# Two routed expert feed-forward passes around a decayed binding attention layer

A Trainium2 kernel in raw Bass, and a series of changes to it. Each change is traced through the code, then its result is given.

The kernel runs five instruction streams by hand-placed semaphores over 4096 tokens in eight groups of four 128-token tiles. In each of two feed-forward passes it normalizes the tokens, picks one of eight experts per token, scatters rows by indirect DMA into per-expert regions of `dispatched`, and builds tables that map 39 blocks of 128 rows to experts. The Tensor engine then transposes each block, multiplies it by the gate and up weights that the Scalar engine copied into the ring `wgu`, and after `silu` and `mul` by the down weights. The Vector engine evacuates each result into `ey`, the GPSIMD queue scatters it to `returned`, and it is read back and added to `xres` at half weight beside a shared expert. Between the passes, a decayed scan and one mixing matmul per tile form the attention step.

## The inputs

The reference program's inputs, by name, type and shape:

~~~text
L0_attn_x: float32 [16, 256, 128]
L0_attn_bind_key: float32 [128]
L0_attn_unbind_key: float32 [128]
L0_attn_gate: float32 [1]
L0_attn_decay: float32 []
L0_ffn_up: float32 [8, 256, 128]
L0_ffn_gate: float32 [8, 256, 128]
L0_ffn_down: float32 [8, 128, 256]
L0_ffn_router: float32 [8, 128]
L0_ffn_w_up_s: float32 [256, 128]
L0_ffn_w_gate_s: float32 [256, 128]
L0_ffn_w_down_s: float32 [128, 256]
~~~

## The kernel

This version passes the check below.

~~~python
from contextlib import ExitStack
import concourse.bass as bass
from concourse import mybir
ALU = mybir.AluOpType
ACT = mybir.ActivationFunctionType
AX = mybir.AxisListType
F32 = mybir.dt.float32
BF16 = mybir.dt.bfloat16
I32 = mybir.dt.int32
P = 128
C = 128
E = 8
SHARED = E
H = 256
HH = H // P
B, T = 16, 256
N = B * T
NT = N // P
TPG = 4
G = NT // TPG
GC = TPG * P
ROW = C + 4
CAP = N + P
X_LOADS = ((0, 1), (1, 2), (2, 4), (4, G))
AHEAD = 3
NB = NT + E - 1
NBL = NB + 1
BU = 8
PAIRS = NBL // 2
LOADS = NBL // BU
WR = 4
AHEAD_UP = 3
DUMP = N + E * P
PADS_SP = 5
EPS = 1e-05
DOWN = HH
SHARED_PARTS = [(0, 0)] + [part for g in range(G) for part in ((g, 1), (g + 1, 0), (g, DOWN)) if part[0] < G]
PER_STEP = 2
EARLY = PER_STEP * (G - 1)
LATE = EARLY + 5
ROUTE_STEPS = 7
RSTD_STEPS = 2
N_CONST = 9
N_TABLE_CONST = 5 + BU
def build(nc, x_in, gu_in, dn_in, router_in, bind_in, unbind_in, gate_in, decay_in, out):
    x_dram = x_in.rearrange("b t c -> (b t) c").rearrange("(i p) c -> p i c", p=P)
    out_dram = out.rearrange("b t c -> (b t) c").rearrange("(i p) c -> p i c", p=P)
    dispatched = nc.dram_tensor("dispatched", [E * CAP, ROW], F32, kind="Internal")
    returned = nc.dram_tensor("returned", [DUMP * (E + 1), C], F32, kind="Internal")
    returned_tiles = returned[0:N, :].rearrange("(i p) c -> p i c", p=P)
    with ExitStack() as ctx:
        def sb(name, shape, dt=F32):
            return ctx.enter_context(nc.sbuf_tensor(name, shape, dt))
        def sem(name):
            return ctx.enter_context(nc.semaphore(name))
        gu = sb("gu", [P, E + 1, 2 * H])
        dn = sb("dn", [P, E + 1, HH, C])
        routerT = sb("routerT", [P, E])
        ident = sb("ident", [P, P])
        before = sb("before", [P, P], BF16)
        ones = sb("ones", [P, P], BF16)
        region = sb("region", [P, E], BF16)
        prefer = sb("prefer", [P, TPG * E])
        pad_base = sb("pad_base", [P, E])
        upto = sb("upto", [P, E, E])
        block_no = sb("block_no", [P, NBL])
        block_dump = sb("block_dump", [P, NBL])
        minus_half = sb("minus_half", [P, TPG])
        minus_one = sb("minus_one", [P, TPG])
        pads = sb("pads", [P, E, ROW])
        hank_b = sb("hank_b", [P, P])
        hank_u = sb("hank_u", [P, P])
        mix = sb("mix", [P, C])
        gate = sb("gate", [P, 1])
        decay = sb("decay", [P, 2])
        keep = sb("keep", [P, GC])
        xres = sb("xres", [P, NT, C])
        xn = sb("xn", [P, NT, ROW])
        xa = sb("xa", [P, 2 * TPG, C])
        xnT = sb("xnT", [P, G, GC])
        scanned = sb("scanned", [P, 2, GC])
        st = {k: sb("st_" + k, [P, TPG, 6]) for k in "fa"}
        mv = {k: sb("mv_" + k, [P, NT, 2]) for k in "fa"}
        var = {k: sb("var_" + k, [P, NT]) for k in "fa"}
        minus_mean = {k: sb("minus_mean_" + k, [P, NT]) for k in "fa"}
        scale = {k: sb("scale_" + k, [P, NT]) for k in "fa"}
        shift = {k: sb("shift_" + k, [P, NT]) for k in "fa"}
        scale_more = sb("scale_more", [P, NT])
        top = sb("top", [P, TPG])
        cand = sb("cand", [P, TPG, E])
        first = sb("first", [P, TPG])
        chosen = sb("chosen", [P, 2, TPG + 1, E], BF16)
        place = sb("place", [P, TPG, E])
        slot = sb("slot", [P, NT], I32)
        pad_row = sb("pad_row", [P, E], I32)
        n_up = sb("n_up", [P, E], I32)
        n_blk = sb("n_blk", [P, E], I32)
        blk = sb("blk", [P, E])
        blk_upto = sb("blk_upto", [P, E, E])
        blk_end = sb("blk_end", [P, E])
        last_blk = sb("last_blk", [P, 1])
        real_blk = sb("real_blk", [P, NBL])
        past = sb("past", [P, NBL, E])
        past_n = sb("past_n", [P, NBL, E])
        blk_exp = sb("blk_exp", [P, NBL])
        blk_from = sb("blk_from", [P, NBL])
        unused = sb("unused", [P, E])
        to_replica = sb("to_replica", [P, NBL], I32)
        digit = sb("digit", [P, BU])
        packed = sb("packed", [P, LOADS, BU])
        tab_exp = sb("tab_exp", [P, LOADS], I32)
        tab_row = sb("tab_row", [P, NBL], I32)
        sg = sb("sg", [P, HH, GC])
        hs = sb("hs", [P, 2, HH, GC])
        xs = sb("xs", [P, NBL, ROW])
        token = sb("token", [P, NBL], I32)
        xsT = sb("xsT", [P, 2, 2, P])
        eg = sb("eg", [P, WR, H])
        eh = sb("eh", [P, WR, H])
        wgu = sb("wgu", [P, WR, 2 * H])
        ey = sb("ey", [P, NBL, C])
        back = ey
        bank = [ctx.enter_context(nc.psum_tensor(f"bank{i}", [P, GC], F32)) for i in range(8)]
        tp = {"f": bank[0], "a": bank[1]}
        rt = bank[2]
        o_ps = bank[3]
        g_ps, u_ps = [bank[4], bank[6]], [bank[5], bank[7]]
        LOG, RANK, TOT = slice(0, TPG * E), slice(TPG * E, 2 * TPG * E), slice(2 * TPG * E, (2 * TPG + 1) * E)
        const_made = sem("const_made")
        table_const = sem("table_const")
        const_chain = sem("const_chain")
        x_in = [sem(f"x_in{i}") for i in range(len(X_LOADS))]
        router_ready, small_in = sem("router_ready"), sem("small_in")
        shared_in, experts_in = sem("shared_in"), sem("experts_in")
        tanh_done, mix_raw = sem("tanh_done"), sem("mix_raw")
        setup = sem("setup")
        bn_done = {k: sem("bn_done_" + k) for k in "fa"}
        stats = {k: sem("stats_" + k) for k in "fa"}
        rstd_done = {k: sem("rstd_done_" + k) for k in "fa"}
        normed = {k: sem("normed_" + k) for k in "fa"}
        turned = {k: sem("turned_" + k) for k in "fa"}
        xnT_ready = sem("xnT_ready")
        logits = sem("logits")
        route = sem("route")
        ranked = sem("ranked")
        slotted = sem("slotted")
        sent = sem("sent")
        gu_done = sem("gu_done")
        silu_done, mult_done = sem("silu_done"), sem("mult_done")
        down_done, half_done = sem("down_done"), sem("half_done")
        totals = sem("totals")
        pads_at = sem("pads_at")
        tabs, table_ready = sem("tabs"), sem("table_ready")
        pad_sent = sem("pad_sent")
        back_in = [sem(f"back_in{k}") for k in range(G)]
        x1_done = sem("x1_done")
        scan_done, mixed = sem("scan_done"), sem("mixed")
        selfed, x2_done = sem("selfed"), sem("x2_done")
        blk_in = [sem(f"blk_in{b}") for b in range(NBL)]
        blk_out = sem("blk_out")
        blk_tok = sem("blk_tok")
        blk_turn, blk_xT = sem("blk_turn"), sem("blk_xT")
        blk_wgu = sem("blk_wgu")
        blk_gu, blk_silu, blk_mul = sem("blk_gu"), sem("blk_silu"), sem("blk_mul")
        blk_dn, blk_y = sem("blk_dn"), sem("blk_y")
        x3_done, stored = sem("x3_done"), sem("stored")
        block = ctx.enter_context(nc.Block())
        def tiles(buf, k):
            return buf[:, k * TPG:(k + 1) * TPG, :]
        def cols(buf, k):
            return buf[:, k * TPG:(k + 1) * TPG]
        def tile(buf, i):
            return buf[:, bass.ds(i, 1), :].rearrange("p a c -> p (a c)")
        def by_tile(ap):
            return ap.rearrange("p (t e) -> p t e", t=TPG)
        def valid(k):
            return 0 <= k < G
        def steps(body, ahead):
            for k in range(-ahead, G):
                body(k)
        def parts_at(k, i):
            return SHARED_PARTS[PER_STEP * (k - 1) + i:][:1] if 1 <= k < G else []
        def parts_done(last, down):
            return sum((part == DOWN) == down for g, part in SHARED_PARTS[:last])
        def expert_of(digits, b):
            return digits >> 3 * (b % BU) & E - 1
        def y_of(b):
            return bank[2 + b % 2][:, 0:C]
        def load_digits(eng, i):
            return eng.value_load(tab_exp[0:1, i:i + 1], min_val=0, max_val=E ** BU - 1)
        def send_pads(eng, experts):
            for e in experts:
                row = eng.value_load(pad_row[0:1, e:e + 1], min_val=0, max_val=E * CAP - P)
                eng.dma_start(dispatched[bass.ds(row, P), :], pads[:, e, :]).then_inc(pad_sent, 16)
        def wait_pos(eng, s, value):
            if value > 0:
                eng.wait_ge(s, value)
        @block.sync
        def _(sp):
            def load_x(i):
                lo, hi = X_LOADS[i]
                sp.dma_start(xres[:, lo * TPG:hi * TPG, :], x_dram[:, lo * TPG:hi * TPG, :]).then_inc(x_in[i], 16)
            load_x(0)
            load_x(1)
            sp.dma_start(routerT[:], router_in).then_inc(router_ready, 16)
            sp.dma_start(gu[:, SHARED, :], gu_in[:, SHARED, :]).then_inc(shared_in, 16)
            sp.dma_start(dn[:, SHARED, :, :], dn_in[:, SHARED, :, :]).then_inc(shared_in, 16)
            load_x(2)
            for key, hank in ((bind_in, hank_b), (unbind_in, hank_u)):
                windows = bass.AP(key.tensor, 0, [[1, P], [1, P]])
                sp.dma_start(hank[:], windows).then_inc(small_in, 16)
            sp.dma_start(gate[:], gate_in.partition_broadcast(P)).then_inc(small_in, 16)
            sp.dma_start(decay[:, 0:1], decay_in.partition_broadcast(P)).then_inc(small_in, 16)
            load_x(3)
            sp.dma_start(gu[:, 0:E, :], gu_in[:, 0:E, :]).then_inc(experts_in, 16)
            sp.dma_start(dn[:, 0:E, :, :], dn_in[:, 0:E, :, :]).then_inc(experts_in, 16)
            def block_row(b):
                return sp.value_load(tab_row[0:1, b:b + 1], min_val=0, max_val=E * CAP - P)
            sp.wait_ge(table_const, N_TABLE_CONST)
            for f in range(2):
                sp.wait_ge(pads_at, f + 1)
                send_pads(sp, range(0, PADS_SP))
                sp.wait_ge(table_ready, f + 1)
                rows = [block_row(b) for b in range(2)]
                sp.wait_ge(pad_sent, 16 * E * (f + 1))
                sp.wait_ge(sent, 16 * NT * (f + 1))
                for b in range(NBL):
                    row = rows[b] if b < 2 else block_row(b)
                    sp.dma_start(xs[:, b, :], dispatched[bass.ds(row, P), :]).then_inc(blk_in[b], 16)
                sp.wait_ge(blk_out, 16 * NB * (f + 1))
                for k in range(G):
                    sp.dma_start(tiles(back, k),
                                 returned_tiles[:, k * TPG:(k + 1) * TPG, :]).then_inc(back_in[k], 16)
            sp.wait_ge(stored, 16 * G)
        @block.gpsimd
        def _(pool):
            chained = [0]
            small = dict(allow_small_or_imprecise_dtypes=True)
            def chain(ins):
                chained[0] += 1
                ins.then_inc(const_chain, 1)
                pool.wait_ge(const_chain, chained[0])
            chain(nc.gpsimd.memset(ident[:], 0.0))
            nc.gpsimd.affine_select(out=ident[:], in_=ident[:], compare_op=ALU.not_equal, fill=1.0, base=0,
                                    pattern=[[-1, P]], channel_multiplier=1).then_inc(const_made, 1)
            nc.gpsimd.memset(minus_half[:], -0.5).then_inc(const_made, 1)
            nc.gpsimd.memset(minus_one[:], -1.0).then_inc(const_made, 1)
            nc.gpsimd.iota(xn[:, :, C:C + 1].bitcast(I32), [[P, NT], [0, 1]], base=0, channel_multiplier=1,
                           **small).then_inc(const_made, 1)
            last_row = pool.to_reg(E * CAP - 1)
            last_back = pool.to_reg(DUMP * (E + 1) - 1)
            def rstd(kind, n, k):
                s = rstd_done[kind]
                pool.wait_ge(stats[kind], n + 1)
                sc = cols(scale[kind], k)
                nc.gpsimd.tensor_tensor(sc, cols(var[kind], k), minus_half[:], ALU.pow).then_inc(s, 1)
                pool.wait_ge(s, n * RSTD_STEPS + 1)
                if kind == "a":
                    nc.gpsimd.tensor_tensor(cols(scale_more, k), sc, minus_one[:], ALU.subtract)
                nc.gpsimd.tensor_tensor(cols(shift[kind], k), sc, cols(minus_mean[kind], k),
                                        ALU.mult).then_inc(s, 1)
            def scatter(f, k):
                pool.wait_ge(slotted, f * G + k + 1)
                for i in range(k * TPG, (k + 1) * TPG):
                    nc.gpsimd.indirect_dma_start(
                        dispatched[:, :], bass.IndirectOffsetOnAxis(slot[:, i:i + 1], 0),
                        xn[:, i, :], None, bounds_check=last_row).then_inc(sent, 16)
            def first_ffn(k):
                if valid(k + AHEAD):
                    rstd("f", k + AHEAD, k + AHEAD)
                if valid(k):
                    scatter(0, k)
            def middle(k):
                if valid(k + 4):
                    rstd("a", k + 4, k + 4)
                if valid(k + 2):
                    rstd("f", G + k + 2, k + 2)
                if valid(k):
                    scatter(1, k)
            def experts(f):
                def tokens(pair):
                    pool.wait_ge(blk_turn, f * PAIRS + pair + 1)
                    two = slice(2 * pair, 2 * pair + 2)
                    nc.gpsimd.tensor_tensor(token[:, two], xs[:, two, C].bitcast(I32), to_replica[:, two],
                                            ALU.add).then_inc(blk_tok, 1)
                def send(b):
                    pool.wait_ge(blk_tok, f * PAIRS + b // 2 + 1)
                    pool.wait_ge(blk_y, f * NB + b + 1)
                    nc.gpsimd.indirect_dma_start(
                        returned[:, :], bass.IndirectOffsetOnAxis(token[:, b:b + 1], 0),
                        ey[:, b, :], None, bounds_check=last_back).then_inc(blk_out, 16)
                pool.wait_ge(table_ready, f + 1)
                tokens(0)
                for b in range(NB):
                    if b % 2 == 0 and b + 2 < NBL:
                        tokens(b // 2 + 1)
                    send(b)
            pool.wait_ge(const_made, 3)
            first_ffn(-AHEAD)
            nc.gpsimd.memset(xn[:, :, C + 1:ROW], 0.0).then_inc(const_made, 1)
            chain(nc.gpsimd.memset(ones[:], 1.0))
            nc.gpsimd.affine_select(out=before[:], in_=ones[:], compare_op=ALU.is_gt, fill=0.0, base=0,
                                    pattern=[[1, P]], channel_multiplier=-1).then_inc(const_made, 1)
            nc.gpsimd.iota(by_tile(prefer[:]), [[0, TPG], [-1, E]], base=E, channel_multiplier=0,
                           **small).then_inc(const_made, 1)
            nc.gpsimd.iota(region[:], [[CAP // P, E]], base=0, channel_multiplier=0, **small).then_inc(const_made, 1)
            nc.gpsimd.memset(chosen[:, 0, TPG, :], 0.0).then_inc(const_made, 1)
            for k in range(1 - AHEAD, 1):
                first_ffn(k)
            nc.gpsimd.iota(pad_base[:], [[CAP, E]], base=0, channel_multiplier=0, **small).then_inc(table_const, 1)
            nc.gpsimd.iota(block_no[:], [[1, NBL]], base=0, channel_multiplier=0, **small).then_inc(table_const, 1)
            nc.gpsimd.iota(block_dump[:], [[DUMP, NBL]], base=0, channel_multiplier=0,
                           **small).then_inc(table_const, 1)
            for u in range(BU):
                nc.gpsimd.memset(digit[:, u:u + 1], float(E ** u)).then_inc(table_const, 1)
            chain(nc.gpsimd.memset(upto[:], 1.0))
            nc.gpsimd.affine_select(out=upto[:], in_=upto[:], compare_op=ALU.is_ge, fill=0.0, base=0,
                                    pattern=[[1, E], [-1, E]], channel_multiplier=0).then_inc(table_const, 1)
            chain(nc.gpsimd.memset(pads[:], 0.0))
            nc.gpsimd.iota(pads[:, :, C:C + 1].bitcast(I32), [[P, E], [0, 1]], base=N, channel_multiplier=1,
                           **small).then_inc(table_const, 1)
            for k in range(1, G):
                first_ffn(k)
            experts(0)
            steps(middle, 4)
            experts(1)
        @block.scalar
        def _(act):
            def norm(kind, n, k, dst, at):
                act.wait_ge(rstd_done[kind], (n + 1) * RSTD_STEPS)
                for t in range(TPG):
                    i = k * TPG + t
                    nc.scalar.activation(dst[:, at * TPG + t, 0:C], xres[:, i, :], ACT.Identity,
                                         bias=shift[kind][:, i:i + 1],
                                         scale=scale[kind][:, i:i + 1]).then_inc(normed[kind], 1)
            def add_self(k):
                act.wait_ge(normed["a"], (k + 1) * TPG)
                for i in range(k * TPG, (k + 1) * TPG):
                    last = nc.scalar.activation(xres[:, i, :], xres[:, i, :], ACT.Identity,
                                                bias=shift["a"][:, i:i + 1], scale=scale_more[:, i:i + 1])
                last.then_inc(selfed, 1)
            def evac_rows(n):
                act.wait_ge(turned["f"], n + 1)
                wait_pos(act, gu_done, (n - G + 1) * HH)
                nc.scalar.activation(xnT[:, n % G, :], tp["f"][:], ACT.Copy).then_inc(xnT_ready, 1)
            def shared(f, g, part):
                if part < HH:
                    silu_half(f * G + g, part)
            def silu_half(n, h):
                act.wait_ge(gu_done, n * HH + h + 1)
                wait_pos(act, mult_done, (n - 1) * HH + h + 1)
                nc.scalar.activation(sg[:, h, :], g_ps[h][:], ACT.Silu).then_inc(silu_done, 1)
            def front(f, k):
                n = f * G + k
                if valid(k):
                    evac_rows(n)
                if f == 1 and valid(k + 2):
                    add_self(k + 2)
                if valid(k + 1):
                    norm("f", n + 1, k + 1, xn, k + 1)
                for g, part in parts_at(k, 0):
                    shared(f, g, part)
                if f == 1 and valid(k + 3):
                    wait_pos(act, turned["a"], k + 2)
                    norm("a", k + 3, k + 3, xa, (k + 3) % 2)
                for g, part in parts_at(k, 1):
                    shared(f, g, part)
                if k == G - 1:
                    act.wait_ge(pads_at, f + 1)
                    send_pads(act, range(PADS_SP, E))
            digits = [None]
            def copy_up(b):
                if b % BU == 0:
                    digits[0] = load_digits(act, b // BU)
                nc.scalar.activation(wgu[:, b % WR, :], tile(gu, expert_of(digits[0], b)),
                                     ACT.Copy).then_inc(blk_wgu, 1)
            def before_experts(f):
                for g, part in SHARED_PARTS[EARLY:LATE - 1]:
                    shared(f, g, part)
                wait_pos(act, blk_gu, f * NB)
                act.wait_ge(experts_in, 16 * 2)
                act.wait_ge(table_ready, f + 1)
                for b in range(AHEAD_UP):
                    copy_up(b)
                shared(f, *SHARED_PARTS[LATE - 1])
            def experts(f):
                def evac_pair(pair):
                    act.wait_ge(blk_turn, f * PAIRS + pair + 1)
                    nc.scalar.activation(xsT[:, pair % 2, :, :],
                                         bank[pair % 2][:, 0:2 * P].rearrange("p (s c) -> p s c", s=2),
                                         ACT.Copy).then_inc(blk_xT, 1)
                def silu(b):
                    act.wait_ge(blk_gu, f * NB + b + 1)
                    nc.scalar.activation(eg[:, b % WR, :], bank[4 + b % WR][:, 0:H], ACT.Silu).then_inc(blk_silu, 1)
                evac_pair(0)
                silu(0)
                for b in range(NB):
                    if b + 1 < NB:
                        silu(b + 1)
                    if b == 0:
                        evac_pair(1)
                    if b + AHEAD_UP < NB:
                        copy_up(b + AHEAD_UP)
                    if b % 2 and b + 3 < NBL:
                        evac_pair((b + 3) // 2)
            def first_ffn(k):
                front(0, k)
                if k == 0:
                    act.wait_ge(small_in, 16 * 4)
                    nc.scalar.activation(decay[:, 1:2], decay[:, 0:1], ACT.Tanh, scale=0.5).then_inc(tanh_done, 1)
            nc.scalar.preload_act_table(ACT.Silu)
            steps(first_ffn, 1)
            before_experts(0)
            experts(0)
            for g, part in SHARED_PARTS[LATE:]:
                shared(0, g, part)
            steps(lambda k: front(1, k), 3)
            before_experts(1)
            experts(1)
            for g, part in SHARED_PARTS[LATE:]:
                shared(1, g, part)
            for k in range(G):
                act.wait_ge(x3_done, k + 1)
                act.dma_start(out_dram[:, k * TPG:(k + 1) * TPG, :], tiles(xres, k)).then_inc(stored, 16)
        @block.vector
        def _(dve):
            def stats_of(kind, n, k):
                wait_pos(dve, stats[kind], n)
                for t in range(TPG):
                    moments(kind, k, t)
                aggregate(kind, n, k)
            def moments(kind, k, t):
                nc.vector.bn_stats(st[kind][:, t, :], xres[:, k * TPG + t, :]).then_inc(bn_done[kind], 1)
            def aggregate(kind, n, k):
                done, m = bn_done[kind], tiles(mv[kind], k)
                dve.wait_ge(done, n * (TPG + 1) + TPG)
                for t in range(TPG):
                    last = nc.vector.bn_aggr(m[:, t, :], st[kind][:, t, :])
                last.then_inc(done, 1)
                dve.wait_ge(done, (n + 1) * (TPG + 1))
                nc.vector.tensor_scalar(cols(var[kind], k), m[:, :, 1], EPS, None, ALU.add)
                nc.vector.tensor_scalar(cols(minus_mean[kind], k), m[:, :, 0], -1.0, None,
                                        ALU.mult).then_inc(stats[kind], 1)
            def add_half(k, what, done):
                nc.vector.scalar_tensor_tensor(out=tiles(xres, k), in0=what, scalar=0.5, in1=tiles(xres, k),
                                               op0=ALU.mult, op1=ALU.add).then_inc(done, 1)
            def add_back(f, k, done):
                dve.wait_ge(back_in[k], 16 * (f + 1))
                dve.wait_ge(half_done, f * G + k + 1)
                add_half(k, tiles(back, k), done)
            def scan(k):
                dve.wait_ge(turned["a"], k + 1)
                wait_pos(dve, mixed, k - 1)
                nc.vector.tensor_tensor_scan(scanned[:, k % 2, :], keep[:], tp["a"][:], 0.0, ALU.mult,
                                             ALU.add).then_inc(scan_done, 1)
            def add_retrieved(k):
                dve.wait_ge(mixed, k + 1)
                dve.wait_ge(selfed, k + 1)
                nc.vector.tensor_tensor(tiles(xres, k), by_tile(tp["a"][:]), tiles(xres, k),
                                        ALU.add).then_inc(x2_done, 1)
                dve.wait_ge(x2_done, k + 1)
            def shared(f, g, part):
                if part < HH:
                    mult(f * G + g, part)
                else:
                    add_shared(f * G + g, g)
            def mult(n, h):
                dve.wait_ge(silu_done, n * HH + h + 1)
                wait_pos(dve, down_done, n - 1)
                nc.vector.tensor_tensor(hs[:, n % 2, h, :], sg[:, h, :], u_ps[h][:], ALU.mult).then_inc(mult_done, 1)
            def add_shared(n, k):
                dve.wait_ge(down_done, n + 1)
                add_half(k, by_tile(o_ps[:]), half_done)
            def choose(n, q, kind, m, k):
                step = [0]
                def link(ins):
                    step[0] += 1
                    ins.then_inc(route, 1)
                    if valid(k) and step[0] <= TPG:
                        moments(kind, k, step[0] - 1)
                    dve.wait_ge(route, n * ROUTE_STEPS + step[0])
                lg, pr, one = by_tile(rt[:, LOG]), by_tile(prefer[:]), chosen[:, q, 0:TPG, :]
                dve.wait_ge(logits, n + 1)
                wait_pos(dve, route, n * ROUTE_STEPS)
                if valid(k):
                    wait_pos(dve, stats[kind], m)
                link(nc.vector.tensor_reduce(top[:], lg, AX.X, ALU.max))
                link(nc.vector.tensor_tensor(cand[:], lg, top[:].unsqueeze(2).to_broadcast([P, TPG, E]), ALU.is_ge))
                link(nc.vector.tensor_tensor(cand[:], cand[:], pr, ALU.mult))
                link(nc.vector.tensor_reduce(first[:], cand[:], AX.X, ALU.max))
                link(nc.vector.tensor_tensor(one, pr, first[:].unsqueeze(2).to_broadcast([P, TPG, E]), ALU.is_equal))
                with nc.allow_low_precision("whole numbers up to NT"):
                    nc.vector.tensor_reduce(chosen[:, 1 - q, TPG, :], chosen[:, q, :, :].rearrange("p t e -> p e t"),
                                            AX.X, ALU.add).then_inc(route, 1)
                if valid(k):
                    aggregate(kind, m, k)
            def place_rows(n, k, q):
                dve.wait_ge(ranked, n + 1)
                wait_pos(dve, slotted, n)
                nc.vector.tensor_tensor(place[:], by_tile(rt[:, RANK]), chosen[:, q, 0:TPG, :],
                                        ALU.mult).then_inc(route, 1)
                dve.wait_ge(route, (n + 1) * ROUTE_STEPS)
                with nc.allow_low_precision("whole numbers"):
                    nc.vector.tensor_reduce(cols(slot, k), place[:], AX.X, ALU.add).then_inc(slotted, 1)
            def front(f, k):
                n, q = f * G + k, k % 2
                kind, later = ("f", k + AHEAD) if f == 0 else ("a", k + 4)
                if f == 0 and valid(later):
                    load = [i for i, (lo, hi) in enumerate(X_LOADS) if lo <= later < hi][0]
                    dve.wait_ge(x_in[load], 16)
                if valid(k):
                    choose(n, q, kind, later, later)
                elif f == 0 and valid(later):
                    stats_of(kind, later, later)
                for g, part in parts_at(k, 0):
                    shared(f, g, part)
                if f == 1 and valid(k + 2):
                    add_retrieved(k + 2)
                    stats_of("f", n + 2, k + 2)
                if valid(k):
                    place_rows(n, k, q)
                if k == G - 1:
                    pads_behind(f)
                for g, part in parts_at(k, 1):
                    shared(f, g, part)
            def before_experts(f):
                block_experts()
                tables()
                for g, part in SHARED_PARTS[EARLY:LATE]:
                    shared(f, g, part)
            def add_first(k):
                if valid(k + 4):
                    add_back(0, k + 4, x1_done)
                    dve.wait_ge(x1_done, k + 5)
                    if k < 0:
                        stats_of("a", k + 4, k + 4)
            def middle(k):
                if valid(k + 2):
                    scan(k + 2)
                add_first(k)
                front(1, k)
                if k < -2:
                    shared(0, *SHARED_PARTS[k + 2])
            def pads_behind(f):
                dve.wait_ge(totals, f + 1)
                if f == 0:
                    dve.wait_ge(table_const, N_TABLE_CONST)
                wait_pos(dve, table_ready, f)
                nc.vector.tensor_tensor(pad_row[:], rt[:, TOT], pad_base[:], ALU.add).then_inc(pads_at, 1)
            tab_steps = [0]
            def link(ins):
                tab_steps[0] += 1
                ins.then_inc(tabs, 1)
                dve.wait_ge(tabs, tab_steps[0])
            def block_experts():
                tot = rt[:, TOT]
                link(nc.vector.tensor_scalar(n_up[:], tot, float(P - 1), None, ALU.add))
                link(nc.vector.tensor_scalar(n_blk[:], n_up[:], P.bit_length() - 1, None, ALU.logical_shift_right))
                link(nc.vector.tensor_copy(blk[:], n_blk[:]))
                link(nc.vector.tensor_tensor(blk_upto[:], upto[:], blk[:].unsqueeze(1).to_broadcast([P, E, E]),
                                             ALU.mult))
                link(nc.vector.tensor_reduce(blk_end[:], blk_upto[:], AX.X, ALU.add))
                link(nc.vector.tensor_scalar(last_blk[:], blk_end[:, E - 1:E], -1.0, None, ALU.add))
                link(nc.vector.tensor_scalar(real_blk[:], block_no[:], last_blk[:], None, ALU.min))
                link(nc.vector.tensor_tensor(past[:], real_blk[:].unsqueeze(2).to_broadcast([P, NBL, E]),
                                             blk_end[:].unsqueeze(1).to_broadcast([P, NBL, E]), ALU.is_ge))
                link(nc.vector.tensor_reduce(blk_exp[:], past[:], AX.X, ALU.add))
                link(nc.vector.tensor_scalar(unused[:], blk[:], float(-P), float(CAP), ALU.mult, ALU.add))
            def tables():
                link(nc.vector.tensor_tensor(past_n[:], past[:], unused[:].unsqueeze(1).to_broadcast([P, NBL, E]),
                                             ALU.mult))
                link(nc.vector.tensor_reduce(blk_from[:], past_n[:], AX.X, ALU.add))
                link(nc.vector.scalar_tensor_tensor(out=to_replica[:], in0=real_blk[:], scalar=float(-DUMP),
                                                    in1=block_dump[:], op0=ALU.mult, op1=ALU.add))
                link(nc.vector.tensor_tensor(packed[:], blk_exp[:].rearrange("p (j s) -> p j s", s=BU),
                                             digit[:].unsqueeze(1).to_broadcast([P, LOADS, BU]), ALU.mult))
                with nc.allow_low_precision("whole numbers below 2 ** 24"):
                    link(nc.vector.tensor_reduce(tab_exp[:], packed[:], AX.X, ALU.add))
                nc.vector.scalar_tensor_tensor(out=tab_row[:], in0=real_blk[:], scalar=float(P), in1=blk_from[:],
                                               op0=ALU.mult, op1=ALU.add).then_inc(table_ready, 1)
            def experts(f):
                def mul(b):
                    dve.wait_ge(blk_silu, f * NB + b + 1)
                    nc.vector.tensor_tensor(eh[:, b % WR, :], eg[:, b % WR, :], bank[4 + b % WR][:, H:2 * H],
                                            ALU.mult).then_inc(blk_mul, 1)
                def evac_y(b):
                    dve.wait_ge(blk_dn, f * NB + b + 1)
                    nc.vector.tensor_copy(ey[:, b, :], y_of(b)).then_inc(blk_y, 1)
                mul(0)
                for b in range(NB):
                    if b > 0:
                        evac_y(b - 1)
                    if b + 1 < NB:
                        mul(b + 1)
                evac_y(NB - 1)
            def prepare_attention():
                dve.wait_ge(mix_raw, 1)
                nc.vector.tensor_scalar(mix[:], tp["a"][:, 0:C], gate[:], None, ALU.mult).then_inc(setup, 1)
                dve.wait_ge(tanh_done, 1)
                nc.vector.tensor_scalar(decay[:, 0:1], decay[:, 1:2], 0.5, 0.5, ALU.mult, ALU.add).then_inc(setup, 1)
                nc.vector.memset(keep[:], 1.0).then_inc(setup, 1)
                dve.wait_ge(setup, 3)
                nc.vector.tensor_scalar(keep[:], keep[:], decay[:, 0:1], None, ALU.mult).then_inc(setup, 1)
                dve.wait_ge(setup, 4)
                nc.vector.memset(keep[:].rearrange("p (b t) -> p b t", t=T)[:, :, 0], 0.0).then_inc(setup, 1)
                dve.wait_ge(setup, 5)
            def first_ffn(k):
                front(0, k)
                if k == 2:
                    prepare_attention()
            steps(first_ffn, AHEAD)
            before_experts(0)
            nc.vector.memset(chosen[:, 0, TPG, :], 0.0).then_inc(setup, 1)
            experts(0)
            for g, part in SHARED_PARTS[LATE:-2]:
                shared(0, g, part)
            steps(middle, 4)
            before_experts(1)
            experts(1)
            for g, part in SHARED_PARTS[LATE:-1]:
                shared(1, g, part)
            for k in range(G):
                add_back(1, k, x3_done)
                if k == 2:
                    shared(1, *SHARED_PARTS[-1])
        @block.tensor
        def _(pe):
            def turn(kind, n, src, at, free):
                wait_pos(pe, free, n)
                for t in range(TPG):
                    pe.wait_ge(normed[kind], n * TPG + t + 1)
                    last = nc.tensor.transpose(tp[kind][:, t * P:(t + 1) * P], src[:, at * TPG + t, 0:C], ident[:])
                last.then_inc(turned[kind], 1)
            def shared(f, g, part):
                n = f * G + g
                if part < HH:
                    gate_up(n, g, part)
                else:
                    down(n)
            def gate_up(n, g, h):
                pe.wait_ge(xnT_ready, n + 1)
                wait_pos(pe, mult_done, (n - 1) * HH + h + 1)
                for ps, at in ((g_ps[h], h * P), (u_ps[h], H + h * P)):
                    last = nc.tensor.matmul(ps[:], gu[:, SHARED, at:at + P], xnT[:, g, :], start=True, stop=True)
                last.then_inc(gu_done, 1)
            def down(n):
                pe.wait_ge(mult_done, (n + 1) * HH)
                wait_pos(pe, half_done, n)
                for t in range(TPG):
                    for h in range(HH):
                        last = nc.tensor.matmul(o_ps[:, t * C:(t + 1) * C], hs[:, n % 2, h, t * P:(t + 1) * P],
                                                dn[:, SHARED, h, :], start=(h == 0), stop=(h == HH - 1))
                last.then_inc(down_done, 1)
            def front(f, k):
                n, q = f * G + k, k % 2
                if n == 1:
                    pe.wait_ge(shared_in, 16 * 2)
                for g, part in parts_at(k, 0):
                    shared(f, g, part)
                if valid(k):
                    if n == 0:
                        pe.wait_ge(router_ready, 16)
                        pe.wait_ge(const_made, N_CONST)
                    pe.wait_ge(xnT_ready, n + 1)
                    wait_pos(pe, route, n * ROUTE_STEPS)
                    for t in range(TPG):
                        last = nc.tensor.matmul(rt[:, t * E:(t + 1) * E], xnT[:, k, t * P:(t + 1) * P], routerT[:],
                                                start=True, stop=True)
                    last.then_inc(logits, 1)
                if f == 1 and valid(k + 2):
                    pe.wait_ge(scan_done, k + 3)
                    for t in range(TPG):
                        last = nc.tensor.matmul(tp["a"][:, t * C:(t + 1) * C], scanned[:, q, t * P:(t + 1) * P],
                                                mix[:], start=True, stop=True)
                    last.then_inc(mixed, 1)
                for g, part in parts_at(k, 1):
                    shared(f, g, part)
                if valid(k + 1):
                    turn("f", n + 1, xn, k + 1, xnT_ready)
                if valid(k):
                    pe.wait_ge(route, n * ROUTE_STEPS + ROUTE_STEPS - 1)
                    if k == G - 1:
                        count_all()
                    ranks = by_tile(rt[:, RANK])
                    nc.tensor.matmul(ranks, before[:], chosen[:, q, 0:TPG, :], start=True, stop=False)
                    for t in range(TPG - 1):
                        nc.tensor.matmul(ranks[:, t + 1:TPG, :], ones[:],
                                         chosen[:, q, t:t + 1, :].to_broadcast([P, TPG - 1 - t, E]),
                                         start=False, stop=False)
                    nc.tensor.matmul(ranks, ones[:], chosen[:, q, TPG:TPG + 1, :].to_broadcast([P, TPG, E]),
                                     start=False, stop=False)
                    nc.tensor.matmul(ranks, ones[:], region[:].unsqueeze(1).to_broadcast([P, TPG, E]),
                                     start=False, stop=True).then_inc(ranked, 1)
                if f == 1 and valid(k + 3):
                    turn("a", k + 3, xa, 1 - q, x2_done)
            def count_all():
                nc.tensor.matmul(rt[:, TOT], ones[:], chosen[:, G % 2, TPG, :], start=True,
                                 stop=True).then_inc(totals, 1)
            def experts(f):
                def turn_pair(pair):
                    for t in range(2):
                        pe.wait_ge(blk_in[2 * pair + t], (f + 1) * 16)
                        last = nc.tensor.transpose(bank[pair % 2][:, t * P:(t + 1) * P], xs[:, 2 * pair + t, 0:C],
                                                   ident[:])
                    last.then_inc(blk_turn, 1)
                def gate_up_block(b):
                    if b % 2 == 0:
                        pe.wait_ge(blk_xT, f * PAIRS + b // 2 + 1)
                    if b % 2 or b < AHEAD_UP:
                        pe.wait_ge(blk_wgu, f * NB + b + 1)
                    for i in range(2 * HH):
                        last = nc.tensor.matmul(bank[4 + b % WR][:, i * P:(i + 1) * P],
                                                wgu[:, b % WR, i * P:(i + 1) * P], xsT[:, b // 2 % 2, b % 2, :],
                                                start=True, stop=True)
                    last.then_inc(blk_gu, 1)
                digits = [None]
                def down_block(b):
                    if b % BU == 0:
                        digits[0] = load_digits(pe, b // BU)
                    weights = tile(dn[:].rearrange("p e h c -> p e (h c)"), expert_of(digits[0], b))
                    pe.wait_ge(blk_mul, f * NB + b + 1)
                    for h in range(HH):
                        last = nc.tensor.matmul(y_of(b), eh[:, b % WR, h * P:(h + 1) * P],
                                                weights[:, h * C:(h + 1) * C],
                                                start=(h == 0), stop=(h == HH - 1))
                    last.then_inc(blk_dn, 1)
                pe.wait_ge(table_ready, f + 1)
                pe.wait_ge(experts_in, 16 * 2)
                turn_pair(0)
                pe.wait_ge(half_done, f * G + parts_done(LATE, down=True))
                pe.wait_ge(mult_done, f * G * HH + parts_done(LATE, down=False))
                gate_up_block(0)
                for b in range(NB):
                    if b + 1 < NB:
                        gate_up_block(b + 1)
                    if b == 0:
                        turn_pair(1)
                    else:
                        down_block(b - 1)
                    if b % 2 and b + 3 < NBL:
                        turn_pair((b + 3) // 2)
                down_block(NB - 1)
                pe.wait_ge(blk_y, (f + 1) * NB)
            def first_ffn(k):
                front(0, k)
                if k == 1:
                    pe.wait_ge(small_in, 16 * 4)
                    nc.tensor.matmul(tp["a"][:, 0:C], hank_u[:], hank_b[:], start=True, stop=True).then_inc(mix_raw, 1)
            pe.wait_ge(const_made, 1)
            steps(first_ffn, 1)
            for g, part in SHARED_PARTS[EARLY:LATE]:
                shared(0, g, part)
            pe.wait_ge(setup, 1)
            experts(0)
            for g, part in SHARED_PARTS[LATE:]:
                shared(0, g, part)
            pe.wait_ge(setup, 6)
            steps(lambda k: front(1, k), 3)
            for g, part in SHARED_PARTS[EARLY:LATE]:
                shared(1, g, part)
            experts(1)
            for g, part in SHARED_PARTS[LATE:]:
                shared(1, g, part)
def kernel(L0_attn_x, L0_attn_bind_key, L0_attn_unbind_key, L0_attn_gate, L0_attn_decay, L0_ffn_up, L0_ffn_gate,
           L0_ffn_down, L0_ffn_router, L0_ffn_w_up_s, L0_ffn_w_gate_s, L0_ffn_w_down_s):
    import numpy as np
    import concourse.bacc as bacc
    from concourse.bass_utils import run_bass_kernel_spmd
    def a(x):
        return np.asarray(x)
    gates = np.concatenate([a(L0_ffn_gate), a(L0_ffn_w_gate_s)[None]], 0)
    ups = np.concatenate([a(L0_ffn_up), a(L0_ffn_w_up_s)[None]], 0)
    gu = np.concatenate([gates, ups], 1).transpose(2, 0, 1)
    downs = np.concatenate([a(L0_ffn_down), a(L0_ffn_w_down_s)[None]], 0)
    dn = downs.reshape(E + 1, C, HH, P).transpose(3, 0, 2, 1)
    arrays = {
        "x": a(L0_attn_x),
        "gu": gu,
        "dn": dn,
        "router": a(L0_ffn_router).T,
        "bind": np.concatenate([a(L0_attn_bind_key)] * 2),
        "unbind": np.concatenate([a(L0_attn_unbind_key)] * 2),
        "gate": a(L0_attn_gate).reshape(1),
        "decay": a(L0_attn_decay).reshape(1),
    }
    arrays = {name: np.ascontiguousarray(v) for name, v in arrays.items()}
    nc = bacc.Bacc("TRN2", target_bir_lowering=False, num_devices=1)
    ins = [nc.dram_tensor("in_" + name, v.shape, mybir.dt.from_np(v.dtype), kind="ExternalInput").ap()
           for name, v in arrays.items()]
    out = nc.dram_tensor("out", (B, T, C), F32, kind="ExternalOutput").ap()
    build(nc, *ins, out)
    r = run_bass_kernel_spmd(nc, [{"in_" + name: v for name, v in arrays.items()}], core_ids=[0])
    return r.results[0]["out"]
~~~

## The check

Each version is built for the chip and then run in the instruction-level simulator with its race detector on. The run must end, and the outputs must be finite and agree with the reference within bounds. A version can fail by a data race (a PSUM bank conflict among them), a semaphore race, a deadlock, NaN or inf, wrong values, a read of memory that it has not written, or a refusal by the build. The simulator fills memory that was never written with NaN and refuses most reads of bytes that still belong to an earlier tile.

## Change 1, to the kernel above

~~~diff
--- before.py
+++ after.py
@@ -30,6 +30,7 @@
 LOADS = NBL // BU
 WR = 4
 AHEAD_UP = 3
+AHEAD_DOWN = 2
 DUMP = N + E * P
 PADS_SP = 5
 EPS = 1e-05
@@ -118,6 +119,7 @@
         eg = sb("eg", [P, WR, H])
         eh = sb("eh", [P, WR, H])
         wgu = sb("wgu", [P, WR, 2 * H])
+        wdn = sb("wdn", [P, WR, HH * C])
         ey = sb("ey", [P, NBL, C])
         back = ey
         bank = [ctx.enter_context(nc.psum_tensor(f"bank{i}", [P, GC], F32)) for i in range(8)]
@@ -526,8 +528,10 @@
             def before_experts(f):
                 block_experts()
                 tables()
-                for g, part in SHARED_PARTS[EARLY:LATE]:
+                for g, part in SHARED_PARTS[EARLY:LATE - 1]:
                     shared(f, g, part)
+                first_weights(f)
+                shared(f, *SHARED_PARTS[LATE - 1])
             def add_first(k):
                 if valid(k + 4):
                     add_back(0, k + 4, x1_done)
@@ -578,6 +582,18 @@
                     link(nc.vector.tensor_reduce(tab_exp[:], packed[:], AX.X, ALU.add))
                 nc.vector.scalar_tensor_tensor(out=tab_row[:], in0=real_blk[:], scalar=float(P), in1=blk_from[:],
                                                op0=ALU.mult, op1=ALU.add).then_inc(table_ready, 1)
+            digits = [None]
+            def copy_down(b):
+                if b % BU == 0:
+                    digits[0] = load_digits(dve, b // BU)
+                nc.vector.tensor_copy(wdn[:, b % WR, :], tile(dn[:].rearrange("p e h c -> p e (h c)"),
+                                                              expert_of(digits[0], b)))
+            def first_weights(f):
+                wait_pos(dve, blk_dn, f * NB)
+                dve.wait_ge(experts_in, 16 * 2)
+                dve.wait_ge(table_ready, f + 1)
+                for b in range(AHEAD_DOWN):
+                    copy_down(b)
             def experts(f):
                 def mul(b):
                     dve.wait_ge(blk_silu, f * NB + b + 1)
@@ -592,6 +608,8 @@
                         evac_y(b - 1)
                     if b + 1 < NB:
                         mul(b + 1)
+                    if b + AHEAD_DOWN < NB:
+                        copy_down(b + AHEAD_DOWN)
                 evac_y(NB - 1)
             def prepare_attention():
                 dve.wait_ge(mix_raw, 1)
@@ -713,15 +731,11 @@
                                                 wgu[:, b % WR, i * P:(i + 1) * P], xsT[:, b // 2 % 2, b % 2, :],
                                                 start=True, stop=True)
                     last.then_inc(blk_gu, 1)
-                digits = [None]
                 def down_block(b):
-                    if b % BU == 0:
-                        digits[0] = load_digits(pe, b // BU)
-                    weights = tile(dn[:].rearrange("p e h c -> p e (h c)"), expert_of(digits[0], b))
                     pe.wait_ge(blk_mul, f * NB + b + 1)
                     for h in range(HH):
                         last = nc.tensor.matmul(y_of(b), eh[:, b % WR, h * P:(h + 1) * P],
-                                                weights[:, h * C:(h + 1) * C],
+                                                wdn[:, b % WR, h * C:(h + 1) * C],
                                                 start=(h == 0), stop=(h == HH - 1))
                     last.then_inc(blk_dn, 1)
                 pe.wait_ge(table_ready, f + 1)
~~~

The change has the Vector engine copy each block's down weights from `dn` into a four-slot ring `wdn`, which `down_block` now reads in place of `dn`. Two things are to be checked: whether the wait on `blk_mul` in `down_block` also covers the `copy_down` of the same block, and whether `copy_down` overwrites a `wdn` slot only after the `down_block` that last read it has finished.

`down_block(b)` waits for `blk_mul` at `f * NB + b + 1`, which `mul(b)` increments. `first_weights` issues `copy_down(0)` and `copy_down(1)`, with `shared(f, *SHARED_PARTS[LATE - 1])` before `mul(0)`. Later `copy_down(b)` stands in iteration `b - 2` and `mul(b)` in iteration `b - 1`, with `evac_y(b - 2)` between them. The Trainium skill's page "PSUM — Partial Sum Buffer" states that the VectorE queue is strict FIFO, so the increment of `mul(b)` also covers the copy. The copies read `dn` behind `dve.wait_ge(experts_in, 16 * 2)`, and 32 is both expert loads in full.

The ring has `WR` = 4 slots, so `copy_down(b)` replaces what `down_block(b - 4)` read. Iteration `b - 2` begins with `evac_y(b - 3)`, which waits for `blk_dn` at `f * NB + b - 2`. That count covers `down_block(b - 3)` and, since matmuls complete in program order, `down_block(b - 4)`. Blocks 0 to 3 of the second pass follow `wait_pos(dve, blk_dn, f * NB)`, which waits for all 39 down products of the first. Each slot is free when it is written.

Verdict: it passes the check.

Result: the version passed the check.

## Change 2, on top of change 1

~~~diff
--- before.py
+++ after.py
@@ -610,7 +610,8 @@
                         mul(b + 1)
                     if b + AHEAD_DOWN < NB:
                         copy_down(b + AHEAD_DOWN)
-                evac_y(NB - 1)
+                for b in range(NB - 2, NB):
+                    evac_y(b)
             def prepare_attention():
                 dve.wait_ge(mix_raw, 1)
                 nc.vector.tensor_scalar(mix[:], tp["a"][:, 0:C], gate[:], None, ALU.mult).then_inc(setup, 1)
@@ -739,7 +740,6 @@
                                                 start=(h == 0), stop=(h == HH - 1))
                     last.then_inc(blk_dn, 1)
                 pe.wait_ge(table_ready, f + 1)
-                pe.wait_ge(experts_in, 16 * 2)
                 turn_pair(0)
                 pe.wait_ge(half_done, f * G + parts_done(LATE, down=True))
                 pe.wait_ge(mult_done, f * G * HH + parts_done(LATE, down=False))
~~~

The change replaces the closing `evac_y(NB - 1)` with a loop over the last two blocks and removes the Tensor engine's wait on `experts_in` in `experts`. Two things are to be checked: whether everything the Tensor engine reads there is ordered after the expert loads without that wait, and whether each block is evacuated once per pass, so that `blk_y` matches the counts its waiters expect.

In `experts` the Tensor engine takes its expert weights from `wgu` and `wdn`. The Scalar engine fills the first behind `act.wait_ge(experts_in, 16 * 2)`, the Vector engine the second behind `dve.wait_ge(experts_in, 16 * 2)`. `gate_up_block(0)` waits for `blk_wgu` and `down_block(0)` for `blk_mul`, both raised after those waits, so the loads stay ordered.

`NB` is 39. The loop calls `evac_y(b - 1)` for `b` from 1 to 38, which is blocks 0 to 37. `range(NB - 2, NB)` then calls it for 37 and 38, so `ey[:, 37, :]` is written twice. Iteration 38 issues neither `mul` nor `copy_down`, so the two copies are adjacent. The second waits for `blk_dn` at 38, a count raised by `down_block(37)`, which waited only for `mul(37)`, issued before both copies. Nothing orders the second write of `ey` after the first.

Both copies carry the same values, so that pair alone would not harm a chip. The extra increment would: `blk_y` reaches 39 before `evac_y(38)`, releasing `send(38)` early. That comes after the repeated write, so the race on `ey` is met first.

Verdict: it fails with a data race.

Result: the version failed with a data race.

~~~text
RaceCondition: Single-core race (core 0)
WRITE(ey) without proper synchronization with prior op WRITE(ey) which is DVE instruction #302, but this WRITE is only synchronized with DVE instructions through #298.
Prior Instruction I-4434 : DVE TensorCopy wait:S[blk_dn]>=38 out=[dt.float32@ey_set+4736:[[5120, 128], [1, 128]]] in=[dt.float32@bank3_set:[[512, 128], [1, 128]]]  update:S[blk_y]++1
Current Instruction I-4436 : DVE TensorCopy wait:S[blk_dn]>=38 out=[dt.float32@ey_set+4736:[[5120, 128], [1, 128]]] in=[dt.float32@bank3_set:[[512, 128], [1, 128]]]  update:S[blk_y]++1
~~~

## Change 3, on top of change 1

~~~diff
--- before.py
+++ after.py
@@ -187,7 +187,7 @@
         def expert_of(digits, b):
             return digits >> 3 * (b % BU) & E - 1
         def y_of(b):
-            return bank[2 + b % 2][:, 0:C]
+            return bank[2 + b % 2][:, b // 2 % 2 * C:(b // 2 % 2 + 1) * C]
         def load_digits(eng, i):
             return eng.value_load(tab_exp[0:1, i:i + 1], min_val=0, max_val=E ** BU - 1)
         def send_pads(eng, experts):
@@ -739,7 +739,6 @@
                                                 start=(h == 0), stop=(h == HH - 1))
                     last.then_inc(blk_dn, 1)
                 pe.wait_ge(table_ready, f + 1)
-                pe.wait_ge(experts_in, 16 * 2)
                 turn_pair(0)
                 pe.wait_ge(half_done, f * G + parts_done(LATE, down=True))
                 pe.wait_ge(mult_done, f * G * HH + parts_done(LATE, down=False))
~~~

The change spreads the outputs of `down_block` over two column ranges in each of two banks and removes the Tensor engine's wait on `experts_in` in `experts`. Two things are to be checked: whether each range `y_of` returns is free of earlier contents still needed when `down_block` writes it, and whether the Tensor engine's remaining waits order its weight reads after the expert loads.

Blocks 0, 2 and 4 take columns 0–127, 128–255 and 0–127 of `bank[2]`; odd blocks do the same in `bank[3]`. `bank[2]` is also `rt`, whose `LOG`, `RANK` and `TOT` lie in columns 0–71. The Vector engine reads `TOT` last for `n_up`, ahead of the `table_ready` increment that the Tensor engine awaits. `bank[3]` is `o_ps`; of the 19 parts before `LATE`, six are downs, and the Tensor engine waits for `half_done` at `f * G + 6`. Inside the loop `down_block(b)` waits for `mul(b)`, which follows `evac_y(b - 2)` in the strict FIFO Vector queue. That is the bank's last reader, so neither its bytes nor its bank is in use, and the range's own block `b - 4` was evacuated earlier still.

`wdn` is read behind `blk_mul`: `copy_down(b)` precedes `mul(b)` and follows the Vector engine's wait for `experts_in` at 32. `wgu` is read behind `blk_wgu`, or for even blocks from 4 behind `blk_xT`, raised by `evac_pair(b // 2)` directly after `copy_up(b)`. Both follow the Scalar engine's wait for 32. Every weight read comes after the loads.

Verdict: it passes the check.

Result: the version passed the check.

## Change 4, on top of change 1

~~~diff
--- before.py
+++ after.py
@@ -739,7 +739,6 @@
                                                 start=(h == 0), stop=(h == HH - 1))
                     last.then_inc(blk_dn, 1)
                 pe.wait_ge(table_ready, f + 1)
-                pe.wait_ge(experts_in, 16 * 2)
                 turn_pair(0)
                 pe.wait_ge(half_done, f * G + parts_done(LATE, down=True))
                 pe.wait_ge(mult_done, f * G * HH + parts_done(LATE, down=False))
~~~

The change removes the Tensor engine's wait on `experts_in` at the start of `experts`, leaving its other waits in place. Two things are to be checked: whether the wait on `blk_wgu` orders each read of `wgu` after the load of `gu` and its copy, and whether the wait on `blk_mul` orders each read of `wdn` after the load of `dn` and its copy.

`gate_up_block` waits for `blk_wgu` at `f * NB + b + 1` when `b % 2 or b < AHEAD_UP`, that is for blocks 0, 1, 2 and every odd one. The count is the increment of `copy_up(b)`. An even block from 4 on waits for `blk_xT` at `f * PAIRS + b // 2 + 1` instead. Scalar iteration `b - 3` issues `copy_up(b)` and then `evac_pair(b // 2)`, and that queue is strict FIFO, so this count covers the copy too. All copies follow `act.wait_ge(experts_in, 16 * 2)` in `before_experts`. The two expert loads add 16 each, so 32 means both have landed.

`down_block(b)` waits for `blk_mul` at `f * NB + b + 1`, raised by `mul(b)`. `copy_down(0)` and `copy_down(1)` are issued in `first_weights`, before `mul(0)`. For later blocks `copy_down(b)` is in iteration `b - 2` and `mul(b)` in iteration `b - 1`, on the strict FIFO Vector queue. Every one follows `dve.wait_ge(experts_in, 16 * 2)`. In `experts` the Tensor engine reads expert weights only from the two rings, so its order after the loads runs through those two engines.

Verdict: it passes the check.

Result: the version passed the check.

## Change 5, to the kernel above

~~~diff
--- before.py
+++ after.py
@@ -30,6 +30,7 @@
 LOADS = NBL // BU
 WR = 4
 AHEAD_UP = 3
+AHEAD_DOWN = 2
 DUMP = N + E * P
 PADS_SP = 5
 EPS = 1e-05
@@ -118,6 +119,7 @@
         eg = sb("eg", [P, WR, H])
         eh = sb("eh", [P, WR, H])
         wgu = sb("wgu", [P, WR, 2 * H])
+        wdn = sb("wdn", [P, WR, HH * C])
         ey = sb("ey", [P, NBL, C])
         back = ey
         bank = [ctx.enter_context(nc.psum_tensor(f"bank{i}", [P, GC], F32)) for i in range(8)]
@@ -725,7 +727,6 @@
                                                 start=(h == 0), stop=(h == HH - 1))
                     last.then_inc(blk_dn, 1)
                 pe.wait_ge(table_ready, f + 1)
-                pe.wait_ge(experts_in, 16 * 2)
                 turn_pair(0)
                 pe.wait_ge(half_done, f * G + parts_done(LATE, down=True))
                 pe.wait_ge(mult_done, f * G * HH + parts_done(LATE, down=False))
~~~

The change adds a constant `AHEAD_DOWN` and a buffer `wdn`, neither of which is used, and removes the Tensor engine's wait on `experts_in` in `experts`. Two things are to be checked: whether the added `wdn` fits in SBUF beside the other buffers, and whether the remaining waits before `down_block` order its direct reads of `dn` after the expert loads.

`wdn` is `[P, WR, HH * C]` in F32, which is 4 × 256 × 4 = 4,096 bytes a partition. The other `sb` buffers come to 174,100 bytes, the largest being `xs` at 21,120 and `ey` at 20,480, so the total is 178,196. The Trainium skill's page "SBUF — State Buffer" gives about 208 KiB usable per partition, 212,992 bytes. The buffer fits with over 34,000 bytes to spare.

`down_block(b)` reads `dn` through `weights` after `pe.wait_ge(blk_mul, f * NB + b + 1)`. `mul(b)` raises that count after waiting for `blk_silu` at the same number, and `silu(b)` raises `blk_silu` on the Scalar engine. In that engine's stream `before_experts` comes ahead of `experts` and holds `act.wait_ge(experts_in, 16 * 2)`. `experts_in` gets 16 from the load of `gu[:, 0:E, :]` and 16 from that of `dn[:, 0:E, :, :]`, so 32 means both have landed. The chain from `experts_in` through `blk_silu` to `blk_mul` puts every read of `dn` in `down_block` after the expert loads. The digits are loaded behind `pe.wait_ge(table_ready, f + 1)`, which stays.

Verdict: it passes the check.

Result: the version passed the check.

## Change 6, on top of change 3

~~~diff
--- before.py
+++ after.py
@@ -604,8 +604,8 @@
                     nc.vector.tensor_copy(ey[:, b, :], y_of(b)).then_inc(blk_y, 1)
                 mul(0)
                 for b in range(NB):
-                    if b > 0:
-                        evac_y(b - 1)
+                    if b > 1:
+                        evac_y(b - 2)
                     if b + 1 < NB:
                         mul(b + 1)
                     if b + AHEAD_DOWN < NB:
~~~

The change makes the Vector engine's loop in `experts` evacuate block `b - 2` instead of block `b - 1`, with the call after the loop left as it is. Two things are to be checked: whether `down_block(b)` and `evac_y(b - 2)` can share a bank without conflict, and whether every block is evacuated in each pass, so that `blk_y` reaches the counts its waiters expect.

`y_of(0)` is columns 0–127 of `bank[2]` and `y_of(2)` columns 128–255 of the same bank. Vector iteration 1 issues `mul(2)` and `copy_down(3)`; iteration 2 then issues `evac_y(0)`, which reads `bank[2]` once `blk_dn` is 1. The Tensor engine's `down_block(2)` waits for `blk_mul` at 3, which `mul(2)` raises, one iteration ahead of `evac_y(0)`. So that wait does not cover the evacuation, and the write of `bank[2]` can run during its read.

The columns are disjoint, but the Trainium skill's page "PSUM — Partial Sum Buffer" states that two engines on one bank and quadrant at once collide even at different addresses. Both accesses span all 128 partitions, so where they overlap a chip raises the error and can corrupt the read.

The counts hold a second fault. The loop evacuates blocks 0 to 36 and the call after it block 38, so block 37 is left out and `blk_y` ends the pass at 38. `send(38)` and `pe.wait_ge(blk_y, (f + 1) * NB)` need 39 and would never proceed. The conflict on `bank[2]` arises at block 2, long before that.

Verdict: it fails with a data race.

Result: the version failed with a data race.

~~~text
PsumBankConflict: PSUM bank conflict (core 0): PE WRITE(bank2) and the earlier DVE READ(bank2) both use PSUM bank 2, partitions 0-31, and nothing orders them: the earlier instruction is DVE instruction #194 and engine PE is only synchronized with DVE instructions through #192. Two engines may not access one 2048-byte PSUM bank within the same 32-partition quadrant at the same time, reads included and whether or not their bytes overlap (here partitions 0-127 on DVE and 0-127 on PE): the bank is one single-ported RAM per partition and the hardware does not arbitrate. On trn2 the NEFF runs to completion and NRT reports TRAINIUM_NC_ERROR_TYPE_PSUM_COLLISION (NRT_EXEC_COMPLETED_WITH_ERR, code 1004), a colliding read can return corrupted data and a colliding Activation or DVE write is mostly dropped; measured for every pairing of a PE write, an Activation read or write and a DVE read or write in one block, clean across quadrants and across banks. Order the two with a semaphore wait, or put them on different banks. (neuron-cc's scheduler fences such pairs, in a pass concourse does not run; Tile serializes the accesses to each PSUM bank.)
[cut]
~~~
